# A change to a kernel

A Trainium2 kernel in raw Bass. Each change is traced through the code before it is run; then its result is given, and at the end why.

## The inputs

The reference program's inputs, by name, type and shape:

~~~text
x: float32 [4, 512, 256]
ctx_1024: float32 [4, 64, 256]
L0_attn_w_q: float32 [256, 256]
L0_attn_w_k: float32 [256, 256]
L0_attn_w_v: float32 [256, 256]
L0_attn_w_o: float32 [256, 256]
L0_xattn_wq: float32 [256, 256]
L0_xattn_bq: float32 [256]
L0_xattn_wk: float32 [256, 256]
L0_xattn_bk: float32 [256]
L0_xattn_wv: float32 [256, 256]
L0_xattn_bv: float32 [256]
L0_xattn_wo: float32 [256, 256]
L0_xattn_bo: float32 [256]
L0_ffn_router_w: float32 [8, 256]
L0_ffn_w1: float32 [8, 1024, 256]
L0_ffn_w2: float32 [8, 256, 1024]
~~~

## The kernel

This version passes the check below. Parts that the changes do not touch are left out, as marked.

~~~python
from contextlib import ExitStack
import concourse.bass as bass
from concourse import mybir
F32 = mybir.dt.float32
BF16 = mybir.dt.bfloat16
F32R = mybir.dt.float32r
I32 = mybir.dt.int32
U32 = mybir.dt.uint32
ALU = mybir.AluOpType
ACT = mybir.ActivationFunctionType
AX = mybir.AxisListType
P = 128
NB, S, D = 4, 512, 256
H, HD = 16, 16
SC = 64
T = NB * S
NT = T // P
QT = S // P
KD = D // P
NE, FF = 8, 1024
KF = FF // P
HG = 4
NU = H // HG
VW = 32
# ... lines 25 to 34 left out
NSLOT = (2 * T) // P + NE - 1
# ... lines 36 to 38 left out
PLANS = (0, full_tiles(NB - 2), full_tiles(NB - 1), NSLOT)
# ... lines 40 to 44 left out
HB = H // 2
# ... lines 46 to 69 left out
MAXW = 3 * H
# ... lines 71 to 76 left out
def decoder_layer(nc, x, xT, ctxT, wqT, wkT, wvT, woT, xwq, xbq, xwk, xbk, xwv, xbv, xwo, xbo,
                  rwT, w1T, w2T, out):
    ctx = ExitStack()
    KB = 1024
    BASE = 16512
    R_CONST = BASE
    R_Q = R_CONST + 11 * KB + 768
    R_K = R_Q + 64 * KB
    R_V = R_K + 64 * KB
    R_O = R_V + 16 * KB
    R_P = R_O + 32 * KB
    R_END = R_P + 20 * KB
    assert R_END <= nc.sbuf_usable_end, (R_END, nc.sbuf_usable_end)
    place = {}
    def sb(name, cols, dt, region, rows=P):
        width = cols * (2 if dt == BF16 else 4)
        at = place.get(region, region)
        place[region] = at + (width + 31) // 32 * 32
        return nc.alloc_sbuf_tensor_at(name, [rows, cols], dt, offset=at)
    def sem(name):
        return ctx.enter_context(nc.semaphore(name))
    def ds(start, n):
        return slice(start, start + n) if isinstance(start, int) else bass.ds(start, n)
# ... lines 100 to 128 left out
    cnt = sb("cnt", NE, F32, R_CONST, 1)
# ... lines 130 to 138 left out
    plan = [sb(f"plan{i}", NSLOT, I32, R_CONST, 1) for i in range(2)]
# ... lines 140 to 148 left out
    place[W_REG] = W_REG
# ... lines 150 to 156 left out
    assert place[W_REG] <= R_K + 64 * KB
    place[R_Q] = R_Q + 48 * KB
    xTb = [sb(f"xTb{b}", KD * S, F32, R_Q) for b in range(NB)]
    assert place[R_Q] <= R_K
    oT = sb("oT", NB * NU * S, F32, R_O)
    probs = [sb(f"probs{i}", S, F32, R_P) for i in range(8)]
    vu = [sb(f"vu{i}", QT * HG * VW, F32, R_P) for i in range(2)]
    wn = D * KD
    place[R_V] = R_V
    xr = sb("xr", NT * D, F32, R_V)
    LATE = R_K + 32 * KB
    place[LATE] = LATE
    wo_s = sb("wo_s", wn, F32, LATE)
    xwq_s = sb("xwq_s", wn, F32, LATE)
    xwo_s = sb("xwo_s", wn, F32, LATE)
    bo_s = sb("bo_s", D, F32, LATE)
    rw_s = sb("rw_s", KD * NE, F32, LATE)
    bq_s = sb("bq_s", KD, F32, LATE)
    bk_s = sb("bk_s", KD, F32, LATE)
    bq4_s = sb("bq4_s", KD, F32, LATE)
    kept = place[LATE]
    xwk_s = sb("xwk_s", wn, F32, LATE)
    xwv_s = sb("xwv_s", wn, F32, LATE)
    ctx_s = sb("ctx_s", wn, F32, LATE)
    bv_s = sb("bv_s", D, F32, LATE)
    assert place[LATE] <= R_K + 48 * KB
    place[LATE] = kept
    ybuf2 = [sb(f"ybuf2_{i}", D, F32, LATE) for i in range(QT)]
    xTs2 = sb("xTs2", KD * S, F32, LATE)
# ... lines 186 to 192 stand in the diff
    k2h = [sb(f"k2h{m}", KW, F32R, R_K) for m in range(KD)]
    k2l = [sb("k2l0", KW, F32R, R_K), at_expert(5, "k2l1", KW, F32R)]
    v2bd = at_expert(2, "v2bd", NB * NP * 2 * VW, F32)
    v2all = at_expert(3, "v2all", NB * D, F32)
    q2t = at_expert(3, "q2t", KD * S, F32)
    qh = sb("qh", KD * S, F32R, R_K)
    ql = sb("ql", KD * S, F32R, R_K)
    assert place[R_K] <= LATE
# ... lines 201 to 206 stand in the diff
    mres2 = sb("mres2", H * QT, F32, R_P)
    m32 = sb("m32", QT * MAXW, BF16, R_P)
    mT2 = sb("mT2", S, BF16, R_P, MAXW)
    assert place[R_P] <= R_END
    Y_REG = R_K + 48 * KB
# ... lines 212 to 216 left out
    mine = sb("mine", HB, F32, Y_REG)
    rec = [sb(f"rec{i}", H, F32, Y_REG) for i in range(2)]
    bst = [[sb(f"bst{ph}_{i}", 6, F32, Y_REG) for i in range(QT)] for ph in range(2)]
    mv = [sb(f"mv{ph}", 2 * QT, F32, Y_REG) for ph in range(2)]
    ve = [sb(f"ve{ph}", QT, F32, Y_REG) for ph in range(2)]
    nm = [sb(f"nm{ph}", QT, F32, Y_REG) for ph in range(2)]
# ... lines 223 to 229 stand in the diff
    w1c = [sb(f"w1c{i}", KD * FF, F32, R_O) for i in range(2)]
    hidT = [sb(f"hidT{i}", FF, F32, R_O) for i in range(2)]
    yw = [sb(f"yw{i}", D, F32, R_O) for i in range(2)]
    place[LATE] = LATE
    xt = [sb(f"xt{i}", D, F32, LATE) for i in range(2)]
    xtT = [sb(f"xtT{i}", D, F32, LATE) for i in range(2)]
    assert place[LATE] == LATE + 2 * 4 * wn
    mt = sb("mt", 2 * NSLOT, F32, Y_REG)
    assert place[Y_REG] <= R_K + 64 * KB
# ... lines 239 to 244 left out
    assert place[R_O] <= R_P
    ps = ctx.enter_context(nc.psum_tensor("ps", [P, 8, 512], F32))
# ... lines 247 to 283 left out
    s_ql = sem("q2_low_ready")
# ... lines 285 to 292 left out
    s_pv2 = sem("pv2_done")
# ... lines 294 to 299 left out
    s_rx = sem("router_exp_ready")
    s_rt = sem("routing_step")
    s_pos = sem("positions_ready")
    s_slot = sem("slots_ready")
    s_disp = [sem(f"metas_scattered_{b}") for b in range(NB)]
    s_cnt = sem("count_matmul_ready")
    s_plan = sem("plan_step")
    s_planned = sem("plan_ready")
    s_we = sem("expert_weights_loaded")
    s_mt = [sem(f"meta_loaded_{n}") for n in range(len(META_GROUPS))]
    s_g = [sem(f"x_gathered_{n}") for n in range(2)]
    s_tpx = sem("tile_x_turned")
# ... lines 312 to 317 stand in the diff
    s_sc = sem("outputs_added")
    s_fin = [sem(f"sums_loaded_{b}") for b in range(NB)]
    s_fs = sem("final_stats")
# ... lines 321 to 348 left out
    def bank(n, k=1):
        return ps[:, n:n + k, :].rearrange("p a b -> p (a b)")
# ... lines 351 to 367 left out
    HID_BANK, OUT_BANK, TURN_BANK = (5, 2), (1, 0), 4
# ... lines 369 to 374 left out
    def third_part(engine, hb, qk):
        part = parts[hb % 2][qk]
        engine.tensor_tensor(part[:, 2 * S:3 * S], tmp[hb % 2][qk][:, :], part[:, S:2 * S],
                             ALU.subtract).then_inc(s_p3[hb % 2], 1)
    @block.sync
    def _(sp):
# ... lines 381 to 391 left out
        sp.dma_start(kst[ROWS:MROWS, :].rearrange("p (a b) -> p a b", b=512),
                     onesrc[:, :].unsqueeze(1).to_broadcast([3, KBUF * HB * S // 512, 512])).then_inc(s_ones, 16)
# ... lines 394 to 443 left out
        def load_residual(b):
            sp.wait_ge(s_vu, 2 + NU * (b + 1))
# ... lines 446 to 449 left out
        sp.wait_ge(s_pv, (NB - 1) * NU * QT)
# ... lines 451 to 456 left out
            sp.dma_start(b_s[:, :], bias.unsqueeze(0).to_broadcast([P, D])).then_inc(s_late, 16)
        load_residual(0)
        load_residual(1)
# ... lines 460 to 468 stand in the diff
            for k, dst in enumerate((x2d, acc)):
                sp.dma_start(dst.rearrange("(n p) d -> p n d", p=P)[:, QT * b:QT * (b + 1), :],
                             x_v[:, QT * b:QT * (b + 1), :]).then_inc((s_x2, s_x2, s_x2m, s_x2l)[b][k], 16)
        sp.wait_ge(s_pv, NUN * QT)
        for e in (0, 1, 6, 7):
            load_expert(e)
        sp.wait_ge(s_k2h, KD)
        sp.wait_ge(s_k2l, KD)
# ... lines 477 to 482 stand in the diff
                sp.wait_ge(s_mm1, t - 1)
            sp.dma_start(w1c[j % 2][:, :].rearrange("p (k f) -> p k f", k=KD),
                         w1T[ds(e, 1)].rearrange("e (k p) f -> p (e k) f", p=P)).then_inc(s_w1c[j % 2], 16)
        def load_meta(t, group):
            row = sp.value_load(plan[1][0:1, ds(t, 1)], min_val=0, max_val=PAD_BLOCK * P)
            sp.dma_start(mt[:, 2 * t:2 * t + 2], metas[ds(row, P), :]).then_inc(s_mt[group], 16)
# ... lines 489 to 491 left out
        sp.wait_ge(s_planned, 1)
# ... lines 493 to 495 left out
        sp.wait_ge(s_on, tiles_of(1, 0) + QT)
        load_w1(0, 0)
        load_metas(1)
# ... lines 499 to 511 stand in the diff
                        sp.wait_ge(s_planned, n + 1)
                        sp.wait_ge(s_disp[n + 1], 16 * 2 * QT)
                if group > 2 and lo - 5 == t:
                    load_metas(group)
        sp.wait_ge(s_sc, 16 * NSLOT)
# ... lines 517 to 525 left out
    def _(pool):
# ... lines 527 to 541 left out
        def copy(to, of, start=0):
# ... lines 543 to 566 left out
        def max_parts(w):
# ... lines 568 to 573 left out
            pool.tensor_tensor(rs[:, :], mx[:, :], out3[:, 0, :], ALU.subtract).then_inc(s_msplit, 1)
# ... lines 575 to 577 left out
            pool.tensor_tensor(out3[:, 2, :], rs[:, :], out3[:, 1, :], ALU.subtract).then_inc(s_m3, 1)
# ... lines 579 to 629 left out
        for i, rows in enumerate(halves_of):
            copy(v2bd_v[rows, :, i, 0:HD],
                 v2all[rows, :].rearrange("p (a i d) -> p a i d", i=2, d=HD)[:, :, i, :],
                 i * SC).then_inc(s_v2bd, 1)
# ... lines 634 to 636 left out
        def k2_blocks(out, part, m):
            pool.tensor_tensor(out[:, :].rearrange("p (b h k) -> p b h k", h=HB, k=SC),
                               part[:, m * NB * SC:(m + 1) * NB * SC].rearrange("p (b k) -> p b k", k=SC).unsqueeze(2)
                               .to_broadcast([P, NB, HB, SC]),
                               mine[:, :].unsqueeze(1).unsqueeze(3).to_broadcast([P, NB, HB, SC]), ALU.mult).then_inc(s_k2l, 1)
# ... lines 642 to 653 left out
        def scatter_metas(b, choices=(0, 1)):
            pool.wait_ge(s_slot, b + 1)
            for k in choices:
                for t in range(QT):
                    pool.indirect_dma_start(metas, bass.IndirectOffsetOnAxis(slot[b % 2][:, k * QT + t:k * QT + t + 1], 0),
                                            meta[k][:, 2 * (QT * b + t):2 * (QT * b + t + 1)], None).then_inc(s_disp[b], 16)
# ... lines 660 to 672 left out
        nothing, last_row = pool.alloc_register("nothing"), pool.alloc_register("last_row")
# ... lines 674 to 679 left out
        def gather(t):
            for group, (lo, hi) in enumerate(META_GROUPS):
                if t == lo:
                    pool.wait_ge(s_mt[group], 16 * (hi - lo))
# ... lines 684 to 703 left out
        scatter_metas(2)
        rstd_of(1, 3)
        for t in range(NSLOT):
            for stored, lo in zip((s_x2m, s_x2l), PLANS[1:3]):
                if t + 3 == lo:
                    for k in range(2):
                        pool.wait_ge(stored[k], 16)
            if t + 3 < NSLOT:
                gather(t + 3)
            scatter(t)
            if 4 <= t <= 5:
                scatter_metas(NB - 1, (t - 4,))
        for b in range(NB):
            sl = slice(QT * b, QT * (b + 1))
            pool.wait_ge(s_fv, 2 * (b + 1))
            pool.tensor_tensor(frs[:, sl], fve[:, sl], halves[:, 0:QT], ALU.pow).then_inc(s_fr, 1)
            pool.wait_ge(s_fr, b + 1)
            pool.tensor_tensor(fmr[:, sl], fnm[:, sl], frs[:, sl], ALU.mult).then_inc(s_fm, 1)
    @block.scalar
    def _(act):
        def part1(hb, qk):
# ... lines 725 to 727 left out
            act.activation(parts[hb % 2][qk][:, 0:S], ps[:, ring_bank("qk"[qk], hb), :], ACT.Copy,
                           scale=SCALE if qk == 0 else 1.0).then_inc(s_p1, 1)
        def part2(hb, qk):
            act.wait_ge(s_mfree, ready("qk"[qk], hb))
            act.activation(parts[hb % 2][qk][:, S:2 * S], tmp[hb % 2][qk][:, :], ACT.Copy).then_inc(s_p2, 1)
        def copy_o2(ph, b, t):
            n = tiles_of(ph, b) + t
            act.wait_ge(s_tp2, n + 1)
            act.activation(o2[n % 2][:, :], ps[:, 2, 0:D], ACT.Copy).then_inc(s_o2, 1)
# ... lines 737 to 760 left out
        def copy_xT(ph, b, pair):
# ... lines 762 to 766 left out
            act.activation(xTs[ph][:, :].rearrange("p (k t) -> p k t", k=KD)[:, :, 2 * P * pair:2 * P * (pair + 1)],
                           ps[:, x_bank(ph, b), :].rearrange("p (k t) -> p k t", k=KD), ACT.Copy).then_inc(s_xTs, 1)
# ... lines 769 to 774 left out
        def q2_out(b, m):
            act.wait_ge(s_q2, KD * b + m + 1)
            act.wait_ge(s_ql, b)
            act.activation(q2t[:, m * S:(m + 1) * S], ps[:, ring2(m), :], ACT.Identity, bias=bq4_s[:, m:m + 1],
                           scale=SCALE).then_inc(s_q2t, 1)
        def q2_high(b):
            act.wait_ge(s_q2t, KD * (b + 1))
            act.activation(qh[:, :], q2t[:, :], ACT.Copy).then_inc(s_qh, 1)
        def exp2(b, p):
            act.wait_ge(s_e2, NP * b + p + 1)
            if b > 0:
                act.wait_ge(s_pv2, NU * (b - 1) + p // 2 + 1)
            act.activation(probs2[p][:, :], ps[:, ring2(p), :], ACT.Exp).then_inc(s_exp2, 1)
        def o2_out(b, g):
            act.wait_ge(s_pv2, NU * b + g + 1)
            act.activation(oT[:, (NU * b + g) * S:(NU * b + g + 1) * S], ps[:, 7, :], ACT.Copy).then_inc(s_oev2, 1)
# ... lines 791 to 798 left out
        def stage(n):
            e1, x, e2, r = (n - k if 0 <= n - k < NB else None for k in (-1, 1, 2, 3))
# ... lines 801 to 817 left out
            if e2 is not None:
                copy_o2(1, e2, 0)
# ... lines 820 to 822 left out
            if e2 is not None:
                copy_o2(1, e2, 1)
# ... lines 825 to 828 left out
            if e2 is not None:
                copy_o2(1, e2, 2)
# ... lines 831 to 834 left out
            if e2 is not None:
                copy_o2(1, e2, 3)
# ... lines 837 to 843 left out
            if e2 is not None:
                normalise(1, e2)
# ... lines 846 to 854 stand in the diff
            copy_o2(1, 2, 3)
            exp2(3, 0)
# ... lines 857 to 872 left out
        def copy_xtT(t, j):
            act.wait_ge(s_tpx, t + 1)
            act.activation(xtT[j % 2][:, :], ps[:, TURN_BANK, 0:D], ACT.Copy).then_inc(s_xtT, 1)
# ... lines 876 to 912 stand in the diff
                           scale=frs[:, n:n + 1]).then_inc(s_fn, 1)
    @block.vector
    def _(dve):
        def rest_of_part1(hb, qk):
# ... lines 917 to 919 left out
            dve.scalar_tensor_tensor(
                out=tmp[hb % 2][qk][:, :], in0=ps[:, ring_bank("qk"[qk], hb), :],
                scalar=SCALE if qk == 0 else 1.0, in1=parts[hb % 2][qk][:, 0:S],
                op0=ALU.mult, op1=ALU.subtract).then_inc(s_mfree, 1)
# ... lines 924 to 950 left out
        for qk, (w_s, w_p) in enumerate(((wq_s, wq_p), (wk_s, wk_p))):
            dve.wait_ge(s_w[qk], 16)
            dve.tensor_copy(w_p[:, :].rearrange("p (a d h) -> p a d h", d=HD, h=HB),
                            w_s[:, :].rearrange("p (a h d) -> p a d h", d=HD, h=HB)).then_inc(s_turn, 1)
# ... lines 955 to 977 left out
        def context_k():
# ... lines 979 to 985 left out
            dve.tensor_tensor(k2tl[:, :], k2t[:, :], k2th[:, :], ALU.subtract).then_inc(s_k2p, 1)
        def k2_high_blocks(m):
            dve.wait_ge(s_fill, FILLED)
            dve.tensor_tensor(k2h[m][:, :].rearrange("p (b h k) -> p b h k", h=HB, k=SC),
                              k2th[:, m * NB * SC:(m + 1) * NB * SC].rearrange("p (b k) -> p b k", k=SC).unsqueeze(2)
                              .to_broadcast([P, NB, HB, SC]),
                              mine[:, :].unsqueeze(1).unsqueeze(3).to_broadcast([P, NB, HB, SC]), ALU.mult).then_inc(s_k2h, 1)
# ... lines 993 to 1011 left out
        def add_residual(ph, b, t):
            n, row = tiles_of(ph, b) + t, QT * b + t
            dve.wait_ge(s_op, n + 1)
            if t == 0:
                dve.wait_ge(*((s_xb, b + 1) if ph == 1 else (s_xr[b], 16)))
                if b > 0:
                    dve.wait_ge(s_xn, rows_of(ph, b - 1) + QT)
            dve.tensor_tensor(ybuf[ph][t][:, :], ps[:, 3, 0:D], xr[:, row * D:(row + 1) * D],
                              ALU.add).then_inc(s_y, 1)
            dve.wait_ge(s_y, n + 1)
            dve.bn_stats(bst[ph][t][:, :], ybuf[ph][t][:, :]).then_inc(s_bn, 1)
            dve.wait_ge(s_bn, n + 1)
            dve.bn_aggr(mv[ph][:, 2 * t:2 * t + 2], bst[ph][t][:, :]).then_inc(s_mv, 1)
            if t == QT - 1:
                dve.wait_ge(s_mv, n + 1)
                mean, var = (mv[ph][:, :].rearrange("p (t c) -> p t c", c=2)[:, :, c] for c in range(2))
                dve.tensor_scalar(ve[ph][:, :], var, EPS, None, ALU.add).then_inc(s_ve, 1)
                dve.tensor_scalar(nm[ph][:, :], mean, -1.0, None, ALU.mult).then_inc(s_ve, 1)
# ... lines 1030 to 1041 left out
        def q2_low(b):
            dve.wait_ge(s_qh, b + 1)
            dve.tensor_tensor(ql[:, :], q2t[:, :], qh[:, :], ALU.subtract).then_inc(s_ql, 1)
# ... lines 1045 to 1049 left out
        def max2_parts(b):
# ... lines 1051 to 1055 left out
            dve.tensor_tensor(mres2[:, :], nmx2[:, :], out3[:, :, 0], ALU.subtract).then_inc(s_m2s, 1)
# ... lines 1057 to 1059 left out
            dve.tensor_tensor(out3[:, :, 2], mres2[:, :], out3[:, :, 1], ALU.subtract).then_inc(s_m2p, 1)
# ... lines 1061 to 1077 left out
        def router_logits(b):
            assert done[0] == RT * b
            dve.wait_ge(s_lg, b + 1)
            logits = ps[:, router_bank(b), 0:QT * NE].rearrange("p (t e) -> p t e", e=NE)
            step(dve.tensor_reduce(rmx[:, :], logits, AX.X, ALU.max, negate=True))
            step(dve.tensor_tensor(v3(lg), logits, over_experts(rmx[:, :]), ALU.add))
            assert done[0] == RT * b + LG_STEP
        def probabilities(b):
            dve.wait_ge(s_rx, b + 1)
            step(dve.tensor_reduce(rsum[:, :], v3(pr), AX.X, ALU.add))
            step(dve.reciprocal(rsum[:, :], rsum[:, :]))
            step(dve.tensor_tensor(v3(pr), v3(pr), over_experts(rsum[:, :]), ALU.mult))
        def choose(b, k):
            weight = meta[k][:, :].rearrange("p (n c) -> p n c", c=2)[:, QT * b:QT * (b + 1), 1]
            step(dve.tensor_reduce(weight, v3(pr), AX.X, ALU.max))
            step(dve.tensor_tensor(v3(same), v3(pr), over_experts(weight), ALU.is_equal))
            step(dve.tensor_tensor(v3(same), v3(same), over_tiles(falling[:, :]), ALU.mult))
            step(dve.tensor_reduce(first[:, :], v3(same), AX.X, ALU.max))
            step(dve.tensor_tensor(choice(k), over_tiles(falling[:, :]), over_experts(first[:, :]), ALU.is_equal))
# ... lines 1097 to 1101 left out
        def slots(b):
            dve.wait_ge(s_pos, b + 1)
# ... lines 1104 to 1114 left out
            assert done[0] == RT * (b + 1)
        dve.wait_ge(s_fill, FILLED)
        planned = [0]
        def plan_step(ins):
            planned[0] += 1
            ins.then_inc(s_plan, 1)
            dve.wait_ge(s_plan, planned[0])
        w3 = wide[:, 0:NE * CAP].rearrange("p (e j) -> p e j", j=CAP)
        w2 = wide[:, 0:NE * NE].rearrange("p (e j) -> p e j", j=NE)
        def tiles_before(tiles):
            plan_step(dve.tensor_tensor(w2, upto[:, :].rearrange("p (e j) -> p e j", j=NE),
                                        tiles.unsqueeze(1).to_broadcast([1, NE, NE]), ALU.mult))
            plan_step(dve.tensor_reduce(ends[:, :], w2, AX.X, ALU.add))
        def slot_plan(lo, hi, skipped):
            n = hi - lo
# ... lines 1130 to 1132 left out
            plan_step(dve.tensor_tensor(wt, numbers[:, 0:n].unsqueeze(2).to_broadcast(tne),
                                        ends[:, :].unsqueeze(1).to_broadcast(tne), ALU.is_ge))
            plan_step(dve.tensor_reduce(planf[0][:, 0:n], wt, AX.X, ALU.add))
            plan_step(dve.tensor_scalar(planf[0][:, 0:n], planf[0][:, 0:n], float(NE - 1), None, ALU.min))
            plan_step(dve.tensor_copy(plan[0][:, lo:hi], planf[0][:, 0:n]))
            plan_step(dve.tensor_tensor(wt2, wt, spare[:, :].unsqueeze(1).to_broadcast(tne), ALU.mult))
            plan_step(dve.tensor_reduce(planf[1][:, 0:n], wt2, AX.X, ALU.add))
            plan_step(dve.scalar_tensor_tensor(out=planf[1][:, 0:n], in0=planf[1][:, 0:n], scalar=skipped,
                                               in1=numbers[:, 0:n], op0=ALU.add, op1=ALU.add))
            plan_step(dve.tensor_scalar(planf[2][:, 0:n], planf[1][:, 0:n], float(PAD_BLOCK), float(P), ALU.min, ALU.mult))
            dve.tensor_copy(plan[1][:, lo:hi], planf[2][:, 0:n]).then_inc(s_planned, 1)
        def make_plan(n):
            last = n == len(PLANS) - 2
            lo, hi = PLANS[n], PLANS[n + 1]
            done_of = done_early[:, 0:NE]
            dve.wait_ge(s_cnt, n + 1)
            plan_step(dve.tensor_copy(cnt[:, :], ps[0:1, 7 if last else 1, 128:128 + NE]))
            plan_step(dve.tensor_tensor(w3, cnt[:, :].unsqueeze(2).to_broadcast([1, NE, CAP]),
                                        (steps if last else steps1)[:, :].unsqueeze(1).to_broadcast([1, NE, CAP]),
                                        ALU.is_gt if last else ALU.is_ge))
            plan_step(dve.tensor_reduce(ntile[:, :], w3, AX.X, ALU.add))
            plan_step(dve.tensor_tensor(left[:, :], ntile[:, :], done_of, ALU.subtract))
            tiles_before(left[:, :])
            plan_step(dve.tensor_scalar(spare[:, :], ntile[:, :], -1.0, float(CAP), ALU.mult, ALU.add))
            plan_step(dve.tensor_tensor(spare[:, :], spare[:, :], done_early[:, 1:NE + 1], ALU.add))
            slot_plan(lo, hi, done_early[:, 0:1])
            if not last:
                plan_step(dve.tensor_tensor(room[:, :], left[:, :], ends[:, :], ALU.subtract))
                plan_step(dve.tensor_scalar(room[:, :], room[:, :], float(hi - lo), 0.0, ALU.add, ALU.max))
                plan_step(dve.tensor_tensor(room[:, :], room[:, :], left[:, :], ALU.min))
                plan_step(dve.tensor_tensor(done_of, done_of, room[:, :], ALU.add))
        def stage(n):
            e1, x, e2, r = (n - k if 0 <= n - k < NB else None for k in (-1, 1, 2, 3))
# ... lines 1166 to 1175 left out
            if e1 is not None:
                norm_o(0, e1, 2)
                add_residual(0, e1, 0)
# ... lines 1179 to 1181 left out
            if r is not None:
                router_logits(r)
            if e1 is not None:
                norm_o(0, e1, 3)
                add_residual(0, e1, 1)
# ... lines 1187 to 1190 left out
            if r is not None:
                probabilities(r)
            if e1 is not None:
                add_residual(0, e1, 2)
                add_residual(0, e1, 3)
            if e2 is not None:
                norm_o(1, e2, 0)
            if x is not None:
                max2_T(x)
            if r is not None:
                choose(r, 0)
            if e2 is not None:
                norm_o(1, e2, 1)
            if r is not None:
                second_choice(r)
            if e2 is not None:
                norm_o(1, e2, 2)
                add_residual(1, e2, 0)
            if r is not None:
                slots(r)
            if e2 is not None:
# ... lines 1212 to 1219 stand in the diff
            norm_o(1, 2, 0)
            row_max2(3, 0)
            row_max2(3, 1)
# ... lines 1223 to 1243 stand in the diff
            router_logits(2)
# ... lines 1245 to 1250 stand in the diff
            norm_o(1, 3, 1)
# ... lines 1252 to 1260 stand in the diff
            dve.wait_ge(s_mm2, t + 1)
            if t >= 2:
                dve.wait_ge(s_sc, 16 * (t - 1))
            dve.tensor_scalar(yw[t % 2][:, :], ps[:, OUT_BANK[t % 2], 0:D], slot_meta(t, 1), None, ALU.mult).then_inc(s_yw, 1)
        for group, (lo, hi) in enumerate(META_GROUPS):
# ... lines 1266 to 1279 stand in the diff
            sl = slice(QT * b, QT * (b + 1))
            dve.wait_ge(s_fin[b], 16)
            for n in tiles:
# ... lines 1283 to 1295 left out
    def _(pe):
# ... lines 1297 to 1310 left out
        def project(hb, qk):
# ... lines 1312 to 1317 left out
            for k in range(KD):
                mm = pe.matmul(ps[:, ring_bank("qk"[qk], hb), :],
                               (wq_p, wk_p)[qk][:, k * D + m * P:k * D + (m + 1) * P],
                               xTb[b][:, k * S:(k + 1) * S], start=(k == 0), stop=(k == KD - 1))
            mm.then_inc(s_mready, 1)
        def project_v(b, i):
# ... lines 1324 to 1326 left out
            for half in range(2):
                for k in range(KD):
                    t = k * S + (2 * i + half) * P
                    mm = pe.matmul(ps[:, ring_bank("v", b, i), half * D:(half + 1) * D], xTb[b][:, t:t + P],
                                   wv_s[:, k * D:(k + 1) * D], start=(k == 0), stop=(k == KD - 1))
            mm.then_inc(s_mready, 1)
# ... lines 1333 to 1361 left out
        def pv(u, kt):
# ... lines 1363 to 1366 left out
            for h in range(HG):
                mm = pe.matmul(ps[VW * h:VW * (h + 1), 7, :],
                               vu[u % 2][:, (kt * HG + h) * VW:(kt * HG + h + 1) * VW],
                               probs[(kt % 2) * HG + h][:, :], start=(kt == 0), stop=(kt == QT - 1))
            mm.then_inc(s_pv, 1)
        def turn_o(ph, b, t):
# ... lines 1373 to 1375 left out
            pe.wait_ge(*((s_oev, NU * (b + 1) + 1) if ph == 0 else (s_oev2, NU * (b + 1))))
            for g in range(NU):
                at = (b * NU + g) * S + t * P
                mm = pe.transpose(ps[:, 0, g * P:(g + 1) * P], oT[:, at:at + P], identf[:, :])
            mm.then_inc(s_tp1, 1)
        def turn_back(ph, b, t):
# ... lines 1382 to 1384 left out
            for k in range(KD):
                mm = pe.transpose(ps[:, 2, k * P:(k + 1) * P], osb[n % 2][:, k * P:(k + 1) * P], identf[:, :])
            mm.then_inc(s_tp2, 1)
        def out_proj(ph, b, t):
# ... lines 1389 to 1392 left out
            for k in range(KD):
                mm = pe.matmul(ps[:, 3, 0:D], o2[n % 2][:, k * P:(k + 1) * P],
                               (wo_s, xwo_s)[ph][:, k * D:(k + 1) * D], start=(k == 0), stop=(k == KD - 1))
            mm.then_inc(s_op, 1)
        def end_step(ph, b, step):
            if 1 <= step <= QT:
                turn_back(ph, b, step - 1)
            if step < QT:
                turn_o(ph, b, step)
            if step >= 2:
                out_proj(ph, b, step - 2)
# ... lines 1404 to 1432 left out
        def context_v():
            pe.wait_ge(s_late, 16 * 11)
            pe.wait_ge(s_mfree, ready("turn", NUN - 1))
            for i in range(2):
                for b in range(NB):
                    for k in range(KD):
                        mm = pe.matmul(ps[i * SC:(i + 1) * SC, b // 2, (b % 2) * D:(b % 2 + 1) * D],
                                       ctx_s[:, k * NB * SC + b * SC:k * NB * SC + (b + 1) * SC],
                                       xwv_s[:, k * D:(k + 1) * D], start=(k == 0), stop=(k == KD - 1))
            mm.then_inc(s_c, 1)
        def context_k():
            for m in range(KD):
                for k in range(KD):
                    mm = pe.matmul(ps[:, 2, m * NB * SC:(m + 1) * NB * SC], xwk_s[:, k * D + m * P:k * D + (m + 1) * P],
                                   ctx_s[:, k * NB * SC:(k + 1) * NB * SC], start=(k == 0), stop=(k == KD - 1))
            mm.then_inc(s_c, 1)
        for u in range(NUN):
            unit(u)
        def turn_x(ph, b, pair):
            e = X_AT[ph, b]
            pe.wait_ge(s_xn, QT * e + 2 * pair + 2)
            pe.wait_ge(s_xTs, 2 * e + pair)
            for i in range(2):
                n = QT * b + 2 * pair + i
                for k in range(KD):
                    mm = pe.transpose(ps[:, x_bank(ph, b), k * 2 * P + i * P:k * 2 * P + (i + 1) * P],
                                      xr[:, n * D + k * P:n * D + (k + 1) * P], identf[:, :])
            mm.then_inc(s_tp3, 1)
        def q2_proj(b, m):
# ... lines 1462 to 1466 left out
            for k in range(KD):
                mm = pe.matmul(ps[:, ring2(m), :], xwq_s[:, k * D + m * P:k * D + (m + 1) * P],
                               xTs[0][:, k * S:(k + 1) * S], start=(k == 0), stop=(k == KD - 1))
            mm.then_inc(s_q2, 1)
        def max2_tile(b, i):
            t, m = i // KD, i % KD
            pe.wait_ge(s_ql, b + 1)
            if i >= 2:
                pe.wait_ge(s_m2f, NP * b + i - 1)
            at, keys = m * S + t * P, slice(b * HB * SC, (b + 1) * HB * SC)
            high, low = qh[:, at:at + P], ql[:, at:at + P]
            pe.matmul(ps[:, ring2(i), :], high, k2h[m][:, keys], start=True, stop=False)
            pe.matmul(ps[:, ring2(i), :], high, k2l[m][:, keys], start=False, stop=False)
            pe.matmul(ps[:, ring2(i), :], low, k2h[m][:, keys], start=False, stop=True).then_inc(s_m2r, 1)
        def max2_turn(b):
            pe.wait_ge(s_m2p, b + 1)
            pe.wait_ge(s_oev2, NU * b)
            for t in range(QT):
                mm = pe.transpose(ps[:, 7, :].bitcast(BF16)[0:MAXW, t * P:(t + 1) * P], m32[:, t * MAXW:(t + 1) * MAXW],
                                  identb[:, :])
            mm.then_inc(s_m2t, 1)
        def exp2_tile(b, p):
# ... lines 1489 to 1494 left out
            high, low = qh[:, m * S:(m + 1) * S], ql[:, m * S:(m + 1) * S]
# ... lines 1496 to 1499 left out
        def pv2(b, g):
            pe.wait_ge(s_exp2, NP * b + 2 * g + 2)
            pe.wait_ge(s_oev2, NU * b + g)
            for i in range(2):
                p = 2 * g + i
                mm = pe.matmul(ps[2 * VW * i:2 * VW * (i + 1), 7, :],
                               v2bd[:, (b * NP + p) * 2 * VW:(b * NP + p + 1) * 2 * VW], probs2[p][:, :], start=True, stop=True)
            mm.then_inc(s_pv2, 1)
        def logits(b, tiles):
            pe.wait_ge(s_xTs, 2 * X_AT[1, b] + 2)
            if b > 0:
                pe.wait_ge(s_rt, RT * (b - 1) + POS_STEP)
            for t in tiles:
                for k in range(KD):
                    mm = pe.matmul(ps[:, router_bank(b), t * NE:(t + 1) * NE], xTs[1][:, k * S + t * P:k * S + (t + 1) * P],
                                   rw_s[:, k * NE:(k + 1) * NE], start=(k == 0), stop=(k == KD - 1))
            mm.then_inc(s_lg, 1)
        def positions(b):
# ... lines 1518 to 1523 left out
            pe.matmul(ps[:, router_bank(b), at:at + QT * NE].rearrange("p (t e) -> p t e", e=NE), onesb[:, :],
                      base[:, :].unsqueeze(1).to_broadcast([P, QT, NE]), start=False, stop=True).then_inc(s_pos, 1)
# ... lines 1526 to 1529 left out
        def stage(n):
            e1, x, e2, r = (n - k if 0 <= n - k < NB else None for k in (-1, 1, 2, 3))
            def e1_step(step):
                if e1 is not None:
                    end_step(0, e1, step)
# ... lines 1535 to 1551 stand in the diff
            if r is not None:
                logits(r, range(QT))
            if x is not None:
                max2_tile(x, 4)
                max2_tile(x, 5)
            e1_step(3)
            if x is not None:
                max2_tile(x, 6)
                max2_tile(x, 7)
            q2_proj(n, 0)
            e1_step(4)
            q2_proj(n, 1)
            e1_step(5)
# ... lines 1565 to 1586 left out
                exp2_tile(x, 7)
                pv2(x, 2)
            e2_step(5)
# ... lines 1590 to 1607 stand in the diff
            end_step(1, 2, 4)
            end_step(1, 2, 5)
# ... lines 1610 to 1615 left out
            turn_x(1, 2, 0)
            pv2(3, 0)
            turn_x(1, 2, 1)
            count(1, 1, 128)
            exp2_tile(3, 4)
            exp2_tile(3, 5)
            pv2(3, 1)
            exp2_tile(3, 6)
            pe.wait_ge(s_plan, 1)
            logits(2, range(QT))
            exp2_tile(3, 7)
            pv2(3, 2)
            pv2(3, 3)
        def count(b, at, col):
            pe.wait_ge(s_rt, RT * (b + 1))
            pe.matmul(ps[:, at, col:col + NE], onesb[:, :], base[:, :], start=True, stop=True).then_inc(s_cnt, 1)
# ... lines 1632 to 1634 left out
        def turn_tile(t, j, turn):
            pe.wait_ge(s_g[j % 2], 16 * (turn + 1))
            if not (isinstance(t, int) and t == 0):
                pe.wait_ge(s_xtT, t)
            for k in range(KD):
                mm = pe.transpose(ps[:, TURN_BANK, k * P:(k + 1) * P], xt[j % 2][:, k * P:(k + 1) * P], identf[:, :])
            mm.then_inc(s_tpx, 1)
        def hidden_part(j, parts):
            for f in parts:
                for k in range(KD):
                    mm = pe.matmul(ps[:, HID_BANK[j % 2] + f // 4, f % 4 * P:(f % 4 + 1) * P],
                                   w1c[j % 2][:, k * FF + f * P:k * FF + (f + 1) * P], xtT[j % 2][:, k * P:(k + 1) * P],
                                   start=(k == 0), stop=(k == KD - 1))
            return mm
        def hidden(t, j, turn):
            pe.wait_ge(s_w1c[j % 2], 16 * (turn + 1))
            pe.wait_ge(s_xtT, t + 1)
            if not (isinstance(t, int) and t < 2):
# ... lines 1653 to 1665 stand in the diff
            if not (last and t + 1 >= NSLOT):
                hidden(t + 1, j + 1, 2 * i + (j + 1) // 2)
            if not (last and t + 2 >= NSLOT):
                turn_tile(t + 2, j, 2 * i + j // 2 + 1)
            expert_out(t, j)
# ... lines 1671 to 1696 stand in the diff
        turn_x(1, 3, 1)
        turn_tile(3, 3, 1)
        expert_out(1, 1)
        hidden(3, 3, 1)
# ... lines 1701 to 1716 stand in the diff
            tile(t, t % 4, t // 4)
    ctx.close()
def kernel(x, ctx_1024, L0_attn_w_q, L0_attn_w_k, L0_attn_w_v, L0_attn_w_o, L0_xattn_wq, L0_xattn_bq, L0_xattn_wk,
# ... lines 1720 to 1725 left out
    arrays = {
        "x": rows, "xT": rows.T, "ctxT": np.asarray(ctx_1024).reshape(NB * SC, D).T,
# ... lines 1728 to 1732 left out
        "w2T": np.asarray(L0_ffn_w2).transpose(0, 2, 1),
# ... lines 1734 to 1742 left out
~~~

## The check

Each version is built for the chip and then run in the instruction-level simulator with its race detector on. The run must end, and the outputs must be finite and agree with the reference within bounds. A version can fail by a data race, a semaphore race, a deadlock, NaN or inf, wrong values, a read of memory that it has not written, or a refusal by the build. The simulator fills memory that was never written with NaN and refuses most reads of bytes that still belong to an earlier tile.

## Change 1, to the kernel above

~~~diff
--- before.py
+++ after.py
@@ -186,7 +186,11 @@
     assert place[LATE] <= R_K + 48 * KB
     def at_expert(e, name, cols, dt, rows=P):
         return sb(name, cols, dt, R_Q + 8 * KB * e, rows)
+    EW = KF * D
     KW = NB * HB * SC
+    SPLIT = KF * (NB - 1) // NB
+    W2_LOADS = NE + 2
+    assert SPLIT * D * 4 == (NB - 1) * HB * SC * 4
     place[R_K] = R_K
     for e in range(2, NE):
         place[R_Q + 8 * KB * e] = R_Q + 8 * KB * e
@@ -201,6 +205,13 @@
     k2t = at_expert(4, "k2t", KD * NB * SC, F32)
     k2th = at_expert(4, "k2th", KD * NB * SC, F32R)
     k2tl = at_expert(4, "k2tl", KD * NB * SC, F32R)
+    place[R_K], place[R_P] = R_K, R_P
+    w2h = [sb(f"w2h{i}", EW, F32R, R_K) for i in range(2)]
+    w2l = [sb(f"w2l{i}", EW, F32R, R_K) for i in range(2)]
+    assert place[R_K] <= LATE
+    hidh = [sb(f"hidh{i}", FF, F32R, R_P) for i in range(2)]
+    hidl = [sb(f"hidl{i}", FF, F32R, R_P) for i in range(2)]
+    assert place[R_P] <= R_END
     place[R_P] = R_P
     probs2 = [sb(f"probs2_{i}", S, F32, R_P) for i in range(NP)]
     nmx2 = sb("nmx2", H * QT, F32, R_P)
@@ -223,7 +234,6 @@
     rstd = [sb(f"rstd{ph}", QT, F32, Y_REG) for ph in range(2)]
     nmr = [sb(f"nmr{ph}", QT, F32, Y_REG) for ph in range(2)]
     assert place[Y_REG] <= R_K + 64 * KB
-    EW = KF * D
     place[R_Q] = R_Q
     wexp = sb("wexp", NE * EW, F32, R_Q)
     place[R_O] = R_O
@@ -312,6 +322,10 @@
     s_xtT = sem("tile_x_copied")
     s_mm1 = sem("hidden_ready")
     s_h = sem("gelu_ready")
+    s_hh = sem("gelu_high_ready")
+    s_hl = sem("gelu_low_ready")
+    s_wh = sem("w2_high_ready")
+    s_wl = sem("w2_low_ready")
     s_w1c = [sem(f"w1_loaded_{k}") for k in range(2)]
     s_mm2 = sem("expert_out_ready")
     s_yw = sem("weighted_out_ready")
@@ -460,9 +474,9 @@
         max_rows(NUN - 1)
         load_residual(2)
         load_residual(3)
-        def load_expert(e):
-            sp.dma_start(wexp[:, ds(e * EW, KF * D)].rearrange("p (k n) -> p k n", k=KF),
-                         w2T[ds(e, 1)].rearrange("e (k p) n -> p (e k) n", p=P)).then_inc(s_we, 16)
+        def load_expert(e, lo=0, hi=KF):
+            sp.dma_start(wexp[:, e * EW + lo * D:e * EW + hi * D].rearrange("p (k n) -> p k n", k=hi - lo),
+                         w2T[e, lo * P:hi * P].rearrange("(k p) n -> p k n", p=P)).then_inc(s_we, 16)
         x_v = xr[:, :].rearrange("p (n d) -> p n d", d=D)
         def store_x2(b):
             sp.wait_ge(s_xn, rows_of(1, b) + QT)
@@ -477,6 +491,11 @@
         load_expert(4)
         store_x2(0)
         store_x2(1)
+        sp.wait_ge(s_ql, NB)
+        load_expert(3)
+        sp.wait_ge(s_pv2, NU * (NB - 1))
+        for e in (2, 5):
+            load_expert(e, 0, SPLIT)
         def load_w1(t, j):
             e = sp.value_load(plan[0][0:1, ds(t, 1)], min_val=0, max_val=NE - 1)
             if not (isinstance(t, int) and t < 2):
@@ -499,13 +518,14 @@
         sp.wait_ge(s_on, tiles_of(1, 1) + QT)
         load_w1(1, 1)
         sp.wait_ge(s_pv2, NU * NB)
-        for e in (2, 3, 5):
-            load_expert(e)
+        for e in (2, 5):
+            load_expert(e, SPLIT, KF)
         store_x2(2)
         load_metas(2)
-        store_x2(NB - 1)
         for t in range(2, NSLOT):
             load_w1(t, t)
+            if t == 3:
+                store_x2(NB - 1)
             for group, (lo, hi) in enumerate(META_GROUPS):
                 for n in (1, 2):
                     if lo == PLANS[n] and t == lo - 5:
@@ -846,9 +866,9 @@
         for n in range(NB):
             stage(n)
         def last_cross():
+            copy_o2(1, 2, 0)
             copy_xT(1, 1, 0)
             copy_xT(1, 1, 1)
-            copy_o2(1, 2, 0)
             copy_o2(1, 2, 1)
             copy_o2(1, 2, 2)
             router_exp(1)
@@ -876,37 +896,60 @@
         def gelu(t, j):
             act.wait_ge(s_mm1, t + 1)
             if not (isinstance(t, int) and t < 2):
+                act.wait_ge(s_hl, t - 1)
+            act.activation(hidT[j % 2][:, :], bank(HID_BANK[j % 2], 2), ACT.Gelu).then_inc(s_h, 1)
+        def gelu_high(t, j):
+            act.wait_ge(s_h, t + 1)
+            if not (isinstance(t, int) and t < 2):
                 act.wait_ge(s_mm2, t - 1)
-            act.activation(hidT[j % 2][:, :], bank(HID_BANK[j % 2], 2), ACT.Gelu).then_inc(s_h, 1)
+            act.activation(hidh[j % 2][:, :], hidT[j % 2][:, :], ACT.Copy).then_inc(s_hh, 1)
+        def w2_high(t, j):
+            e = act.value_load(plan[0][0:1, ds(t, 1)], min_val=0, max_val=NE - 1)
+            if not (isinstance(t, int) and t < 2):
+                act.wait_ge(s_mm2, t - 1)
+            act.activation(w2h[j % 2][:, :], wexp[:, ds(e * EW, EW)], ACT.Copy).then_inc(s_wh, 1)
         copy_o2(1, 3, 0)
         copy_o2(1, 3, 1)
         copy_xtT(0, 0)
         copy_o2(1, 3, 2)
+        act.wait_ge(s_planned, 1)
+        act.wait_ge(s_we, 16 * W2_LOADS)
+        w2_high(0, 0)
         copy_o2(1, 3, 3)
         copy_xtT(1, 1)
         act.activation(ahead[:, 2:3], ahead[:, 1:2], ACT.Gelu)
         gelu(0, 0)
+        gelu_high(0, 0)
+        w2_high(1, 1)
         normalise(1, 3)
-        gelu(1, 1)
-        copy_xtT(2, 2)
+        def slot_front(t, j):
+            last = isinstance(t, int)
+            if not (last and t + 1 >= NSLOT):
+                gelu(t + 1, j + 1)
+            if not (last and t + 2 >= NSLOT):
+                copy_xtT(t + 2, j + 2)
+            if not (last and t + 1 >= NSLOT):
+                gelu_high(t + 1, j + 1)
+            if not (last and t + 2 >= NSLOT):
+                w2_high(t + 2, j + 2)
+        slot_front(0, 0)
         copy_xT(1, 3, 0)
-        gelu(2, 2)
+        slot_front(1, 1)
         copy_xT(1, 3, 1)
-        copy_xtT(3, 3)
-        gelu(3, 3)
+        slot_front(2, 2)
         router_exp(3)
-        copy_xtT(4, 4)
-        gelu(4, 4)
-        copy_xtT(5, 5)
-        with act.Fori(1, NSLOT // 4) as i:
+        for t in range(3, 7):
+            slot_front(t, t)
+        act.wait_ge(s_planned, 2)
+        slot_front(7, 7)
+        for t in range(8, 12):
+            slot_front(t, t)
+        act.wait_ge(s_planned, 3)
+        with act.Fori(3, NSLOT // 4) as i:
             for j in range(4):
-                gelu(4 * i + j + 1, j + 1)
-                copy_xtT(4 * i + j + 2, j + 2)
+                slot_front(4 * i + j, j)
         for t in range(NSLOT // 4 * 4, NSLOT):
-            if t + 1 < NSLOT:
-                gelu(t + 1, t + 1)
-            if t + 2 < NSLOT:
-                copy_xtT(t + 2, t + 2)
+            slot_front(t, t)
         for n in range(NT - QT):
             act.wait_ge(s_fm, n // QT + 1)
             act.activation(xr[:, n * D:(n + 1) * D], xr[:, n * D:(n + 1) * D], ACT.Identity, bias=fmr[:, n:n + 1],
@@ -1212,8 +1255,9 @@
                 norm_o(1, e2, 3)
                 add_residual(1, e2, 1)
                 add_residual(1, e2, 2)
+            q2_low(n)
+            if e2 is not None:
                 add_residual(1, e2, 3)
-            q2_low(n)
         for n in range(NB):
             stage(n)
         def last_cross():
@@ -1223,21 +1267,21 @@
             norm_o(1, 2, 1)
             row_max2(3, 2)
             row_max2(3, 3)
-            router_logits(1)
             norm_o(1, 2, 2)
             add_residual(1, 2, 0)
             row_max2(3, 4)
             row_max2(3, 5)
-            probabilities(1)
+            router_logits(1)
             norm_o(1, 2, 3)
             add_residual(1, 2, 1)
             row_max2(3, 6)
             row_max2(3, 7)
+            add_residual(1, 2, 2)
             max2_parts(3)
-            choose(1, 0)
-            add_residual(1, 2, 2)
             add_residual(1, 2, 3)
             max2_T(3)
+            probabilities(1)
+            choose(1, 0)
             second_choice(1)
             slots(1)
             make_plan(0)
@@ -1245,6 +1289,15 @@
             probabilities(2)
             choose(2, 0)
             second_choice(2)
+        def gelu_low(t):
+            dve.wait_ge(s_hh, t + 1)
+            if t >= 2:
+                dve.wait_ge(s_mm2, t - 1)
+            dve.tensor_tensor(hidl[t % 2][:, :], hidT[t % 2][:, :], hidh[t % 2][:, :], ALU.subtract).then_inc(s_hl, 1)
+        def w2_low(t):
+            e = dve.value_load(plan[0][0:1, t:t + 1], min_val=0, max_val=NE - 1)
+            dve.wait_ge(s_wh, t + 1)
+            dve.tensor_tensor(w2l[t % 2][:, :], wexp[:, ds(e * EW, EW)], w2h[t % 2][:, :], ALU.subtract).then_inc(s_wl, 1)
         def last_end():
             norm_o(1, 3, 0)
             slots(2)
@@ -1252,9 +1305,14 @@
             norm_o(1, 3, 2)
             add_residual(1, 3, 0)
             norm_o(1, 3, 3)
-            for t in range(1, QT):
-                add_residual(1, 3, t)
-            make_plan(1)
+            add_residual(1, 3, 1)
+            add_residual(1, 3, 2)
+            dve.wait_ge(s_planned, 1)
+            w2_low(0)
+            add_residual(1, 3, 3)
+            gelu_low(0)
+            w2_low(1)
+            gelu_low(1)
         last_cross()
         last_end()
         def weigh(t):
@@ -1266,14 +1324,23 @@
             dve.wait_ge(s_mt[group], 16 * (hi - lo))
             for t in range(lo, hi):
                 weigh(t)
-                if t == 1:
+                for n in (1, 2):
+                    if t + 2 == PLANS[n]:
+                        dve.wait_ge(s_planned, n + 1)
+                if t + 2 < NSLOT:
+                    w2_low(t + 2)
+                    gelu_low(t + 2)
+                if t == 0:
+                    make_plan(1)
+                if t == 2:
                     router_logits(3)
                     probabilities(3)
+                if t == 3:
                     choose(3, 0)
                     second_choice(3)
-                if t == 2:
+                if t == 5:
                     slots(3)
-                if t == 3:
+                if t == 6:
                     make_plan(2)
         for b in range(NB):
             tiles = range(QT * b, QT * (b + 1))
@@ -1535,17 +1602,17 @@
             def e2_step(step):
                 if e2 is not None:
                     end_step(1, e2, step)
+            e1_step(0)
+            if x is not None:
+                max2_tile(x, 0)
+                max2_tile(x, 1)
+            e1_step(1)
+            if x is not None:
+                max2_tile(x, 2)
+                max2_tile(x, 3)
             if r is not None:
                 turn_x(1, r, 0)
                 turn_x(1, r, 1)
-            e1_step(0)
-            if x is not None:
-                max2_tile(x, 0)
-                max2_tile(x, 1)
-            e1_step(1)
-            if x is not None:
-                max2_tile(x, 2)
-                max2_tile(x, 3)
             turn_x(0, n, 0)
             e1_step(2)
             turn_x(0, n, 1)
@@ -1590,18 +1657,18 @@
             if x is not None:
                 pv2(x, 3)
         def last_cross():
-            turn_x(1, 1, 0)
-            turn_x(1, 1, 1)
             end_step(1, 2, 0)
             max2_tile(3, 0)
             max2_tile(3, 1)
             end_step(1, 2, 1)
             max2_tile(3, 2)
+            turn_x(1, 1, 0)
             max2_tile(3, 3)
-            logits(1, range(QT))
+            turn_x(1, 1, 1)
             end_step(1, 2, 2)
             max2_tile(3, 4)
             max2_tile(3, 5)
+            logits(1, range(QT))
             end_step(1, 2, 3)
             max2_tile(3, 6)
             max2_tile(3, 7)
@@ -1653,13 +1720,16 @@
                 pe.wait_ge(s_h, t - 1)
             hidden_part(j, range(KF)).then_inc(s_mm1, 1)
         def expert_out(t, j):
-            e = pe.value_load(plan[0][0:1, ds(t, 1)], min_val=0, max_val=NE - 1)
-            pe.wait_ge(s_h, t + 1)
             if not (isinstance(t, int) and t < 2):
                 pe.wait_ge(s_yw, t - 1)
+            pe.wait_ge(s_hl, t + 1)
+            pe.wait_ge(s_wl, t + 1)
             for f in range(KF):
-                mm = pe.matmul(ps[:, OUT_BANK[j % 2], 0:D], hidT[j % 2][:, f * P:(f + 1) * P],
-                               wexp[:, ds(e * EW + f * D, D)], start=(f == 0), stop=(f == KF - 1))
+                high, low = (of[j % 2][:, f * P:(f + 1) * P] for of in (hidh, hidl))
+                w_high, w_low = (of[j % 2][:, f * D:(f + 1) * D] for of in (w2h, w2l))
+                pe.matmul(ps[:, OUT_BANK[j % 2], 0:D], high, w_high, start=(f == 0), stop=False)
+                pe.matmul(ps[:, OUT_BANK[j % 2], 0:D], high, w_low, start=False, stop=False)
+                mm = pe.matmul(ps[:, OUT_BANK[j % 2], 0:D], low, w_high, start=False, stop=(f == KF - 1))
             mm.then_inc(s_mm2, 1)
         def tile(t, j, i):
             last = isinstance(t, int)
@@ -1671,26 +1741,25 @@
         end_step(1, 3, 0)
         positions(2)
         end_step(1, 3, 1)
+        end_step(1, 3, 2)
         pe.wait_ge(s_exp2, NP * NB)
         turn_tile(0, 0, 0)
-        end_step(1, 3, 2)
         count(2, 1, 128)
+        end_step(1, 3, 3)
         pe.wait_ge(s_w1c[0], 16)
         pe.wait_ge(s_xtT, 1)
         hidden_part(0, (0, 1))
-        end_step(1, 3, 3)
-        hidden_part(0, (2, 3))
+        end_step(1, 3, 4)
+        hidden_part(0, (2, 3, 4))
+        end_step(1, 3, 5)
+        hidden_part(0, (5, 6, 7)).then_inc(s_mm1, 1)
         turn_tile(1, 1, 0)
-        end_step(1, 3, 4)
-        hidden_part(0, (4, 5))
-        end_step(1, 3, 5)
-        hidden_part(0, (6, 7)).then_inc(s_mm1, 1)
         pe.wait_ge(s_o2, NE_TILES)
         pe.wait_ge(s_y, NE_TILES)
         hidden(1, 1, 0)
         turn_tile(2, 0, 1)
-        pe.wait_ge(s_planned, 2)
-        pe.wait_ge(s_we, 16 * NE)
+        pe.wait_ge(s_cnt, 2)
+        pe.wait_ge(s_pos, 3)
         expert_out(0, 0)
         turn_x(1, 3, 0)
         hidden(2, 2, 1)
@@ -1701,16 +1770,13 @@
         logits(3, range(QT))
         turn_tile(4, 4, 2)
         expert_out(2, 2)
-        hidden(4, 4, 2)
+        for t in range(3, 6):
+            tile(t, t, 0)
         positions(3)
-        turn_tile(5, 5, 2)
-        expert_out(3, 3)
+        tile(6, 6, 0)
         count(3, 7, 128)
-        with pe.Fori(1, PLANS[1] // 4) as i:
-            for j in range(4):
-                tile(4 * i + j, j, i)
-        pe.wait_ge(s_planned, 3)
-        with pe.Fori(PLANS[1] // 4, NSLOT // 4) as i:
+        tile(7, 7, 0)
+        with pe.Fori(2, NSLOT // 4) as i:
             for j in range(4):
                 tile(4 * i + j, j, i)
         for t in range(NSLOT // 4 * 4, NSLOT):
~~~

### Trace

1. Hunks in order.
 - Constants: EW moves up; SPLIT = 8·3//4 = 6; W2_LOADS = 10; a byte assert.
 - w2h, w2l at R_K; hidh, hidl at R_P. New semaphores s_hh, s_hl, s_wh, s_wl.
 - SP: `load_expert` takes lo and hi; experts 3, 2, 5 load earlier, 2 and 5 in two parts; `store_x2(NB - 1)` moves to t == 3.
 - ACT: `last_cross` order; `gelu_high`, `w2_high`, `slot_front`; the loop starts at 3.
 - DVE: q2_low placement; `last_cross` order; `gelu_low`, `w2_low`; in the weigh loop make_plan(1) at t=0, router work at 2 and 3, slots(3) at 5, make_plan(2) at 6.
 - PE: turn_x placement; three-product `expert_out`; positions(3) before tile 6, count(3) before tile 7; the loop starts at 2.
 - The Pool block is not in the diff.

2. Space. EW = 8·256 = 2048 columns, 8192 B. Four such tensors from R_K take 32768 B, ending exactly at LATE = R_K + 32 KB, so the assert holds. FF·4 = 4096 B, four give 16384 B within the 20480 B of R_P. SPLIT·D·4 = 6144 and 3·8·64·4 = 6144, so the third assert holds.

3. Who owned those bytes? R_K held k2h0, k2h1, k2l0 (8 KB each), then qh and ql (4 KB each). The new names are w2h0, w2h1, w2l0, w2l1. The last old readers are PE matmuls of batch 3. ACT's first write follows `act.wait_ge(s_we, 16 * W2_LOADS)`. Loads of 0, 1, 6, 7, 4, 3 make 6; two halves of each of 2 and 5 make 4; the total is 10. The final two are issued after `sp.wait_ge(s_pv2, NU * NB)`, so batch 3's PE work is over. DVE's w2l0 write follows s_wh ≥ 1, which inherits that order. hidh and hidl cover probs2, read last by pv2(3,·); the same chain covers them.

4. Early partial loads. Expert 2 lies on v2bd, whose batch b takes 8·64 = 512 columns; three batches are 1536 = 6·256. `sp.wait_ge(s_pv2, NU * (NB - 1))` is 12, so batches 0 to 2 have been read. k2l1 under expert 5 has the same 512-column layout in `max2_tile`; the key slice in `exp2_tile` is partly unprinted. Expert 3 lies on v2all and q2t; s_ql = 4 means q2_low(3) has read q2t, and the v2bd copies precede pv2(0), on which exp2(1,·) depends before q2_high(3).

5. Slot reuse. `w2_high(2)` waits s_mm2 ≥ 1, that is expert_out(0), the last reader of w2h0. `w2_low(2)` waits s_wh ≥ 3, inheriting it. `gelu(2)` waits s_hl ≥ 1, so hidT[0] has been read by gelu_low(0), and s_hh was waited by that DVE op. `gelu_high(2)` and `gelu_low(2)` wait s_mm2 ≥ 1. These close. F32R operands appear on both sides of every new matmul.

6. Does the start of the pipeline progress? ACT runs gelu(0), gelu_high(0), w2_high(1), then slot_front(0): gelu(1), copy_xtT(2), gelu_high(1), w2_high(2). w2_high(2) needs expert_out(0), which needs s_hl 1 and s_wl 1. DVE gives both in `last_end`, before gelu_low(1). PE reaches expert_out(0) after turn_tile(2). No cycle here.

7. Now the moved routing work. At DVE t=3 stands second_choice(3), whose result PE `positions(3)` between tile(5) and tile(6) takes as input. The waiting party for slots(3) is Pool: `scatter_metas(NB - 1, (t - 4,))` at `4 <= t <= 5`, which begins `pool.wait_ge(s_slot, b + 1)`, s_slot ≥ 4. The increment itself is in the unprinted body of DVE's `slots`, the only code shown that produces slots for b. Previously slots(3) was called at DVE t=2; now it is at t=5. Does anything before that call depend on Pool getting past its t=4 trip?

8. Pool by hand. Trip t does gather(t+3), scatter(t), then the scatter of metas. Trip 4: gather(7), scatter(4) (needs weigh(4)), then waits for s_slot 4. gather(8) is in trip 5, behind that wait in Pool's program order. Trips 0 to 4 issue gathers 3 to 7, so nothing shown issues 8 earlier.

9. DVE trip 5: weigh(5), w2_low(7), gelu_low(7), then `if t == 5: slots(3)`. weigh(5) needs s_mm2 ≥ 6, expert_out(5) in tile(5), which only needs turn_tile(7), so gather(7) suffices; its s_sc ≥ 64 needs scatters 0 to 3. gelu_low(7) has `dve.wait_ge(s_hh, t + 1)`, s_hh ≥ 8, that is gelu_high(7).

10. ACT: gelu_high(7) is issued by slot_front(6), whose order is gelu(7), copy_xtT(8), gelu_high(7), w2_high(8). gelu(7) needs hidden(7) in tile(6), available from tile 7's data. But copy_xtT(8) has `act.wait_ge(s_tpx, t + 1)`, s_tpx ≥ 9, and only turn_tile(8) supplies the ninth increment. The wait stands ahead of gelu_high(7) on ACT.

11. PE: tile(6,6,0) calls turn_tile(8, 6, 0 + 3 + 1 = 4), which waits `s_g[0]` ≥ 16·5 = 80. Even gathers are 0, 2, 4, 6, 8, so the fifth is gather(8). Up to trip 4 s_g[0] is 64.

12. The ring closes: Pool waits at s_slot 4 before gather(8); DVE's slots(3) stands behind gelu_low(7); that waits for gelu_high(7), behind copy_xtT(8); that waits for turn_tile(8); that waits for gather(8). Could another order rescue it? Each link is an in-order queue or a semaphore whose producer is unique, and none depends on timing. In the version before, slots(3) at t=2 needed only early slots, with no gelu_low in DVE's path.

13. Remaining places. `act.wait_ge(s_planned, 2)` before slot_front(7) precedes w2_high(9), and make_plan(1) at DVE t=0 is reachable since PE issues count(2) beforehand. make_plan(2) at t=6 needs count(3,7), placed before tile(7), which needs slots(3), already stuck. SP's `store_x2(NB - 1)` at t == 3 needs x rows normalised by ACT earlier, and Pool waits for it from PLANS[1] − 3 on or later; full_tiles is not shown, so the trip is unknown.

14. Weighing. Spaces, reuse and load counts close on printed lines. The four-engine cycle around slot 8 is certain on every schedule, with one unseen line (where s_slot is raised) that the call structure leaves little doubt about. The forecast is that Pool, DVE, ACT and PE stop around slots 4 to 8 and the run never ends.

Verdict before the run: it deadlocks (chance of passing: 5 in 100).

### Result

The version failed with a data race.

~~~text
PsumBankConflict: PSUM bank conflict (core 0): PE WRITE(ps) and the earlier DVE READ(ps) both use PSUM bank 1, partitions 0-31, and nothing orders them: the earlier instruction is DVE instruction #651 and engine PE is only synchronized with DVE instructions through #650.
Prior Instruction I-5314 : DVE TensorCopy wait:S[count_matmul_ready]>=2 out=[dt.float32@cnt_80_set:[[8, 1], [1, 8]]] in=[dt.float32@ps_set+640:[[4096, 1], [1, 8]]]  update:S[plan_step]++1
Current Instruction I-9100 :  PE Matmult wait:S[w2_low_ready]>=3 out=[dt.float32@ps_set+512:[[4096, 128], [1, 256]]] in=[dt.float32r@w2h0_163_set:[[2048, 128], [1, 256]], dt.float32r@hidh0_167_set:[[1024, 128], [1, 128]]] start_tensor_calc=True stop_tensor_calc=False tile_size=(128, 128) tile_position=(0, 0) 
~~~

## Why change 1 failed

Another version passed the same check. Against the failing version (the hunks that bear on the fault; 3 others are left out):

~~~diff
--- before.py
+++ after.py
@@ -313,6 +313,7 @@
     s_slot = sem("slots_ready")
     s_disp = [sem(f"metas_scattered_{b}") for b in range(NB)]
     s_cnt = sem("count_matmul_ready")
+    s_taken = sem("count_taken")
     s_plan = sem("plan_step")
     s_planned = sem("plan_ready")
     s_we = sem("expert_weights_loaded")
@@ -731,8 +732,8 @@
             if t + 3 < NSLOT:
                 gather(t + 3)
             scatter(t)
-            if 4 <= t <= 5:
-                scatter_metas(NB - 1, (t - 4,))
+            if 6 <= t <= 7:
+                scatter_metas(NB - 1, (t - 6,))
         for b in range(NB):
             sl = slice(QT * b, QT * (b + 1))
             pool.wait_ge(s_fv, 2 * (b + 1))
@@ -1184,12 +1186,14 @@
                                                in1=numbers[:, 0:n], op0=ALU.add, op1=ALU.add))
             plan_step(dve.tensor_scalar(planf[2][:, 0:n], planf[1][:, 0:n], float(PAD_BLOCK), float(P), ALU.min, ALU.mult))
             dve.tensor_copy(plan[1][:, lo:hi], planf[2][:, 0:n]).then_inc(s_planned, 1)
+        def take_count(n):
+            dve.wait_ge(s_cnt, n + 1)
+            dve.tensor_copy(cnt[:, :], ps[0:1, 7 if n == len(PLANS) - 2 else 1, 128:128 + NE]).then_inc(s_taken, 1)
         def make_plan(n):
             last = n == len(PLANS) - 2
             lo, hi = PLANS[n], PLANS[n + 1]
             done_of = done_early[:, 0:NE]
-            dve.wait_ge(s_cnt, n + 1)
-            plan_step(dve.tensor_copy(cnt[:, :], ps[0:1, 7 if last else 1, 128:128 + NE]))
+            dve.wait_ge(s_taken, n + 1)
             plan_step(dve.tensor_tensor(w3, cnt[:, :].unsqueeze(2).to_broadcast([1, NE, CAP]),
                                         (steps if last else steps1)[:, :].unsqueeze(1).to_broadcast([1, NE, CAP]),
                                         ALU.is_gt if last else ALU.is_ge))
@@ -1284,6 +1288,7 @@
             choose(1, 0)
             second_choice(1)
             slots(1)
+            take_count(0)
             make_plan(0)
             router_logits(2)
             probabilities(2)
@@ -1310,6 +1315,7 @@
             dve.wait_ge(s_planned, 1)
             w2_low(0)
             add_residual(1, 3, 3)
+            take_count(1)
             gelu_low(0)
             w2_low(1)
             gelu_low(1)
@@ -1758,8 +1766,7 @@
         pe.wait_ge(s_y, NE_TILES)
         hidden(1, 1, 0)
         turn_tile(2, 0, 1)
-        pe.wait_ge(s_cnt, 2)
-        pe.wait_ge(s_pos, 3)
+        pe.wait_ge(s_taken, 2)
         expert_out(0, 0)
         turn_x(1, 3, 0)
         hidden(2, 2, 1)
~~~

`count(2, 1, 128)` leaves the counts in PSUM bank 1, columns 128 to 135. `OUT_BANK` is `(1, 0)`, so every even `expert_out` writes bank 1, columns 0 to 255. The kernel before the change ran `make_plan(1)` in `last_end`, and PE held `pe.wait_ge(s_planned, 2)` before `expert_out(0, 0)`. The change moves `make_plan(1)` into the weigh loop at t == 0. It replaces that wait by `s_cnt` and `s_pos`, which PE itself raises and which say nothing of DVE's copy of the counts.

DVE then issues weigh(0), w2_low(2), gelu_low(2) and the count copy. `expert_out(2)` waits only for s_yw 1, s_hl 3 and s_wl 3. Its latest DVE tie is therefore gelu_low(2), by this order #650, and the copy is #651. `ps_set+640` is bank 1, column 128; `ps_set+512` is the same bank.

`expert_out(0)` is ordered, but harmful: weigh(0) needs s_mm2 1, so its `start=True` write overwrites the counts before the copy reads them.

The repair issues `take_count(1)` before `gelu_low(0)` and makes PE wait for `s_taken` 2 before `expert_out(0, 0)`. That is a cure. The ordering rule comes from the message and the code. A chip would be harmed (not run): the counts are lost on every schedule, and the Trainium skill on PSUM says that two engines in one bank and quadrant at once raise a collision and corrupt reads.

The trace in hindsight. Step 13 went wrong. It says make_plan(1) "is reachable since PE issues count(2) beforehand". That checks whether the copy can start, not whether its source in bank 1 survives until then. Step 1 never lists the removal of `pe.wait_ge(s_planned, 2)`, and step 5 checks reuse of w2h, w2l, hidT, hidh and hidl but not of `OUT_BANK`. Setting `ps[0:1, 7 if last else 1, 128:128 + NE]` beside `OUT_BANK[j % 2], 0:D` would have shown the overlap, and weigh(0)'s `dve.wait_ge(s_mm2, t + 1)` the lost order.

The ring of steps 7 to 12 recounts correctly: Pool waits for s_slot 4 before gather(8), while slots(3) stands behind gelu_low(7). It is likely a real second fault (not run), but it lies around slot 8, and the race is met at `expert_out(2)`. Step 14 therefore forecast the wrong outcome, and its claim that reuse closes on printed lines is false for bank 1. The passing version does not have the ring: its `if 6 <= t <= 7` puts gather(8), in trip 5, ahead of the wait.

To carry over. When a PSUM read is moved later, or a wait on its consumer is replaced, list every write to that bank up to the read's new place, and check that the writer is ordered after the read, as by a wait, its own or inherited through another engine, for a semaphore raised by the read or by a later compute instruction on the reading engine.
